# First-chunk step order and weight-split waits in the QKV projection phase

A Trainium2 kernel in raw Bass, reviewed for correctness before it was run.

## The reference

~~~python
import numpy as np
import jax
import jax.numpy as jnp
def _softmax(x, axis=-1):
    return jax.nn.softmax(x, axis=axis)
def _gelu(x):
    return jax.nn.gelu(x, approximate=True)
def _silu(x):
    return jax.nn.silu(x)
def _sigmoid(x):
    return jax.nn.sigmoid(x)
def _layernorm(x, axis=-1, eps=1e-05):
    m = jnp.mean(x, axis=axis, keepdims=True)
    v = jnp.var(x, axis=axis, keepdims=True)
    return (x - m) / jnp.sqrt(v + eps)
def _scatter_add(tgt, idx, src, axis=0):
    return tgt.at[idx].add(src)
def _segment_sum(src, seg, n):
    return jax.ops.segment_sum(src, seg, n)
kernel_name = 'mk_xattn_seq_d1_seqx_r2_3eac05'
def setup_inputs(seed: int=0):
    np.random.seed(seed)
    _w = jnp.asarray
    def _rec_inputs():
        import jax
        import jax.numpy as jnp
        _rk = jax.random.key(seed)
        x = 7.22e-05 + 1 * jax.random.normal(jax.random.fold_in(_rk, 1), (4, 1024, 1024), jnp.float32)
        _lenS = 1024 - jax.random.randint(jax.random.fold_in(_rk, 7), (4,), 0, max(1, 1024 // 4) + 1, jnp.int32)
        _lenS2 = 1024 - jax.random.randint(jax.random.fold_in(_rk, 8), (4,), 0, max(1, 1024 // 4) + 1, jnp.int32)
        _ctx_2048P = jax.random.normal(jax.random.fold_in(_rk, 11), (4, 16, 1024), jnp.float32)
        _ctx_2048c = jax.random.dirichlet(jax.random.fold_in(_rk, 511), 0.3 * jnp.ones((16,), jnp.float32), (4, 1024))
        _ctx_2048t = jnp.einsum('bsk,bkd->bsd', _ctx_2048c, _ctx_2048P)
        _ctx_2048t = _ctx_2048t * jax.lax.rsqrt(jnp.mean(jnp.square(_ctx_2048t)) + 1e-12) * 0.953939
        ctx_2048 = 4.13588e-05 + 0.999923 * (_ctx_2048t + 0.3 * jax.random.normal(jax.random.fold_in(_rk, 611), (4, 1024, 1024), jnp.float32))
        _validS = jnp.arange(1024)[None, :] < _lenS[:, None]
        _validS2 = jnp.arange(1024)[None, :] < _lenS2[:, None]
        _causal = jnp.tril(jnp.ones((1024, 1024), dtype=bool))
        mask_Bx1xSxS2_ff0 = jnp.where(jnp.ones((4, 1, 1024, 1024), dtype=bool), 0.0, -1000000000.0).astype(jnp.float32)
        return (x, ctx_2048, mask_Bx1xSxS2_ff0)
    x, ctx_2048, mask_Bx1xSxS2_ff0 = _rec_inputs()
    def _L0_xattn_setup():
        import jax, jax.numpy as jnp
        import numpy as np
        H = 1024
        NH = 32
        KVH = 8
        HD = H // NH
        GROUPS = NH // KVH
        EPS = 1e-06
        B, L, S = (4, 512, 512)
        def _gqa_forward(hidden_state, encoder_hidden_state, encoder_attention_mask, Wq, bq, Wk, bk, Wv, bv, Wo, bo, gamma, beta):
            b, l, _ = hidden_state.shape
            s = encoder_hidden_state.shape[1]
            q = hidden_state @ Wq + bq
            k = encoder_hidden_state @ Wk + bk
            v = encoder_hidden_state @ Wv + bv
            q = q.reshape(b, l, KVH, GROUPS, HD).transpose(0, 2, 3, 1, 4)
            k = k.reshape(b, s, KVH, HD).transpose(0, 2, 1, 3)
            v = v.reshape(b, s, KVH, HD).transpose(0, 2, 1, 3)
            scale = 1.0 / jnp.sqrt(jnp.asarray(HD, q.dtype))
            scores = jnp.einsum('bkgld,bksd->bkgls', q, k) * scale
            scores = scores + encoder_attention_mask[:, :, None, :, :]
            attn = jax.nn.softmax(scores, axis=-1)
            out = jnp.einsum('bkgls,bksd->bkgld', attn, v)
            out = out.transpose(0, 3, 1, 2, 4).reshape(b, l, H)
            out = out @ Wo + bo
            x = out + hidden_state
            mu = jnp.mean(x, axis=-1, keepdims=True)
            var = jnp.var(x, axis=-1, keepdims=True)
            return (x - mu) * jax.lax.rsqrt(var + EPS) * gamma + beta
        key = jax.random.key(seed)
        ks = jax.random.split(key, 12)
        sd = 0.02
        return {'hidden_state': jax.random.normal(ks[0], (B, L, H), jnp.float32), 'encoder_hidden_state': jax.random.normal(ks[1], (B, S, H), jnp.float32), 'encoder_attention_mask': jnp.zeros((B, 1, L, S), jnp.float32), 'Wq': jax.random.normal(ks[2], (H, H), jnp.float32) * sd, 'bq': jnp.zeros((H,), jnp.float32), 'Wk': jax.random.normal(ks[3], (H, KVH * HD), jnp.float32) * sd, 'bk': jnp.zeros((KVH * HD,), jnp.float32), 'Wv': jax.random.normal(ks[4], (H, KVH * HD), jnp.float32) * sd, 'bv': jnp.zeros((KVH * HD,), jnp.float32), 'Wo': jax.random.normal(ks[5], (H, H), jnp.float32) * sd, 'bo': jnp.zeros((H,), jnp.float32), 'gamma': jnp.ones((H,), jnp.float32), 'beta': jnp.zeros((H,), jnp.float32)}
    _L0_xattn_all = _L0_xattn_setup()
    _L0_xattn_in = {k: v for k, v in _L0_xattn_all.items() if k in ('Wq', 'bq', 'Wk', 'bk', 'Wv', 'bv', 'Wo', 'bo', 'gamma', 'beta')}
    del _L0_xattn_all
    return {'x': x, 'ctx_2048': ctx_2048, 'mask_Bx1xSxS2_ff0': mask_Bx1xSxS2_ff0, 'L0_xattn_Wq': _L0_xattn_in['Wq'], 'L0_xattn_bq': _L0_xattn_in['bq'], 'L0_xattn_Wk': _L0_xattn_in['Wk'], 'L0_xattn_bk': _L0_xattn_in['bk'], 'L0_xattn_Wv': _L0_xattn_in['Wv'], 'L0_xattn_bv': _L0_xattn_in['bv'], 'L0_xattn_Wo': _L0_xattn_in['Wo'], 'L0_xattn_bo': _L0_xattn_in['bo'], 'L0_xattn_gamma': _L0_xattn_in['gamma'], 'L0_xattn_beta': _L0_xattn_in['beta']}
def reference(x, ctx_2048, mask_Bx1xSxS2_ff0, L0_xattn_Wq, L0_xattn_bq, L0_xattn_Wk, L0_xattn_bk, L0_xattn_Wv, L0_xattn_bv, L0_xattn_Wo, L0_xattn_bo, L0_xattn_gamma, L0_xattn_beta):
    import jax
    import jax.numpy as jnp
    def _L0_xattn_ref(hidden_state, encoder_hidden_state, encoder_attention_mask, Wq, bq, Wk, bk, Wv, bv, Wo, bo, gamma, beta):
        import jax, jax.numpy as jnp
        import numpy as np
        H = 1024
        NH = 32
        KVH = 8
        HD = H // NH
        GROUPS = NH // KVH
        EPS = 1e-06
        B, L, S = (4, 512, 512)
        def _gqa_forward(hidden_state, encoder_hidden_state, encoder_attention_mask, Wq, bq, Wk, bk, Wv, bv, Wo, bo, gamma, beta):
            b, l, _ = hidden_state.shape
            s = encoder_hidden_state.shape[1]
            q = hidden_state @ Wq + bq
            k = encoder_hidden_state @ Wk + bk
            v = encoder_hidden_state @ Wv + bv
            q = q.reshape(b, l, KVH, GROUPS, HD).transpose(0, 2, 3, 1, 4)
            k = k.reshape(b, s, KVH, HD).transpose(0, 2, 1, 3)
            v = v.reshape(b, s, KVH, HD).transpose(0, 2, 1, 3)
            scale = 1.0 / jnp.sqrt(jnp.asarray(HD, q.dtype))
            scores = jnp.einsum('bkgld,bksd->bkgls', q, k) * scale
            scores = scores + encoder_attention_mask[:, :, None, :, :]
            attn = jax.nn.softmax(scores, axis=-1)
            out = jnp.einsum('bkgls,bksd->bkgld', attn, v)
            out = out.transpose(0, 3, 1, 2, 4).reshape(b, l, H)
            out = out @ Wo + bo
            x = out + hidden_state
            mu = jnp.mean(x, axis=-1, keepdims=True)
            var = jnp.var(x, axis=-1, keepdims=True)
            return (x - mu) * jax.lax.rsqrt(var + EPS) * gamma + beta
        return _gqa_forward(hidden_state, encoder_hidden_state, encoder_attention_mask, Wq, bq, Wk, bk, Wv, bv, Wo, bo, gamma, beta)
    x = _L0_xattn_ref(x, ctx_2048, mask_Bx1xSxS2_ff0, L0_xattn_Wq, L0_xattn_bq, L0_xattn_Wk, L0_xattn_bk, L0_xattn_Wv, L0_xattn_bv, L0_xattn_Wo, L0_xattn_bo, L0_xattn_gamma, L0_xattn_beta)
    return x
_drawn_inputs = setup_inputs
def setup_inputs(seed=0):
    import zlib
    import numpy as np
    out = dict(_drawn_inputs(seed))
    spreads = {'L0_xattn_bq': (0.0, 0.8),
     'L0_xattn_bk': (0.0, 0.8),
     'L0_xattn_bv': (0.0, 0.1),
     'L0_xattn_bo': (0.0, 0.1),
     'L0_xattn_gamma': (1.0, 0.2),
     'L0_xattn_beta': (0.0, 0.1)}
    factors = {}
    for name, (base, spread) in spreads.items():
        noise = np.random.default_rng([zlib.crc32(name.encode()), seed]).standard_normal(out[name].shape)
        drawn = base * np.exp(spread * noise) if base else spread * noise
        out[name] = jnp.asarray(drawn.astype(out[name].dtype))
    for name, factor in factors.items():
        out[name] = (out[name] * factor).astype(out[name].dtype)
    return out
~~~

## The kernel before

This version passed the check below.

Parts that the change does not touch are left out, as marked.

~~~python
from contextlib import ExitStack
import concourse.bass as bass
from concourse import mybir
F32 = mybir.dt.float32
F32R = mybir.dt.float32r
BF16 = mybir.dt.bfloat16
I32 = mybir.dt.int32
ALU = mybir.AluOpType
ACT = mybir.ActivationFunctionType
AX = mybir.AxisListType
P = 128
B, L, H = 4, 1024, 1024
KVH, HEADS = 8, 4
D = H // (KVH * HEADS)
E = KVH * D
SCALE = float(D) ** -0.5
EPS = 1e-6
CH = 512
NCH = B * L // CH
HALVES = L // CH
CT = H // P
TT = CH // P
NG = B * KVH
ST = L // P
PAIRS = NG // 2
LOWEST = -3.4028234663852886e38
def wait(engine, semaphore, value):
    if not isinstance(value, int) or value > 0:
        engine.wait_ge(semaphore, value)
def wait_before(engine, semaphore, value, counter):
    wait(engine, semaphore, value)
    engine.sem_inc(counter, 1)
def f32(ap):
    return ap.bitcast(F32)
def project_qkv(nc, x, ctx_in, mask, wq, bq, wk, bk, wv, bv, ident_dram, scratch, flags):
    x_v = x.rearrange("b (n t p) c -> (b n) p t c", t=TT, p=P)
    c_v = ctx_in.rearrange("b (n t p) c -> (b n) p t c", t=TT, p=P)
    m_v = mask.rearrange("b o (n t p) s -> (b o n) p t s", t=TT, p=P)
    wq_v = wq.rearrange("(k p) n -> p k n", p=P)
    wk_v = wk.rearrange("(k p) n -> p k n", p=P)
    wv_v = wv.rearrange("(k p) n -> p k n", p=P)
    v_v = scratch["v"].rearrange("(i t p) e -> i t p e", t=TT, p=P)
    q_hi_v, q_lo_v = scratch["q_hi"], scratch["q_lo"]
    k_hi_v, k_lo_v = scratch["k_hi"], scratch["k_lo"]
    with ExitStack() as st:
        sb = lambda name, shape, dt: st.enter_context(nc.sbuf_tensor(name, shape, dt))
        sem = lambda name: st.enter_context(nc.semaphore(name))
        x_tok = sb("x_tok", [P, TT, H], F32)
        c_tok = sb("c_tok", [P, TT, H], F32)
        m_tok = sb("m_tok", [P, TT, H], F32)
        xT_hi, xT_lo = sb("xT_hi", [P, CT, CH], F32R), sb("xT_lo", [P, CT, CH], F32R)
        cT_hi, cT_lo = sb("cT_hi", [P, CT, CH], F32R), sb("cT_lo", [P, CT, CH], F32R)
        wq_hi, wq_lo = sb("wq_hi", [P, CT, H], F32R), sb("wq_lo", [P, CT, H], F32R)
        wk_hi, wk_lo = sb("wk_hi", [P, CT, E], F32R), sb("wk_lo", [P, CT, E], F32R)
        wv_hi, wv_lo = sb("wv_hi", [P, CT, E], F32R), sb("wv_lo", [P, CT, E], F32R)
        out_hi, out_lo = sb("qk_out_hi", [P, 2, CH], F32R), sb("qk_out_lo", [P, 2, CH], F32R)
        v_out = sb("v_out", [P, 2, E], F32)
        ident = sb("ident1", [P, P], F32)
        ones = sb("ones1", [P, P], F32)
        bq_c = sb("bq_c", [P, CT], F32)
        bk_c = sb("bk_c", [P, 2], F32)
        bks_c = sb("bks_c", [P, 2], F32)
        bv_r = sb("bv_r", [P, E], F32)
        absum = sb("absum", [P, NCH * TT], F32)
        bsum = sb("bsum", [P, B], F32)
        tr = [st.enter_context(nc.psum_tensor(f"tr{i}", [P, CH], F32)) for i in range(2)]
        pq = [st.enter_context(nc.psum_tensor(f"pq{i}", [P, CH], F32)) for i in range(4)]
        pkv = [st.enter_context(nc.psum_tensor(f"pkv{i}", [P, CH], F32)) for i in range(2)]
        x_loaded, c_loaded, m_loaded = sem("x_loaded"), sem("c_loaded"), sem("m_loaded")
        w_loaded = [sem(f"w_loaded{i}") for i in range(4)]
        x_first, ident_loaded, consts_loaded = sem("x_first"), sem("ident_loaded"), sem("consts_loaded")
        w_hi, w_lo = sem("w_hi"), sem("w_lo")
        tr_ready, tr_hi, tr_lo = sem("tr_ready"), sem("tr_hi"), sem("tr_lo")
        out_ready, hi_done, out_done = sem("out_ready"), sem("hi_done"), sem("out_done")
        qk_stored = [sem(f"qk_stored{i}") for i in range(2)]
        v_stored = [sem(f"v_stored{i}") for i in range(2)]
        mask_summed, small_done, flag_ready = sem("mask_summed"), sem("small_done"), sem("flag_ready")
        ones_set = sem("ones_set")
        T, OUT, QK, V = 2 * CT, 14, 10, 4
        tr_ctx = lambda i, k: CT + T * i + k
        tr_x = lambda i, k: T * i + k
        w_tok = [tok[:].rearrange("p t (h c) -> p (t h) c", c=CH) for tok in (m_tok, c_tok)]
        wkv = x_tok[:].rearrange("p t c -> p (t c)").rearrange("p (w k e) -> p w k e", w=2, e=E)
        W = 2 * CT
        def steps(first, last):
            behind = 3 if first else 0
            for m in range(CT + behind):
                if m >= behind:
                    yield "tc", m - behind
                if m < CT:
                    yield "q", m
            x_at = [(0, 1), (2, 3), (4, 5), (6,), (7,), ()]
            for n in range(6):
                yield ("k", n) if n < 2 else ("v", n - 2)
                if not last:
                    for k in x_at[n]:
                        yield "tx", k
        def iterations(engine, body):
            body(0, True, False)
            with engine.Fori(1, NCH - 1) as i:
                body(i, False, False)
            body(NCH - 1, False, True)
        block = st.enter_context(nc.Block())
        @block.sync
        def _(sp):
            half, low = H // 2, CT // 2
            sp.dma_start(ident[:], ident_dram).then_inc(ident_loaded, 16)
            sp.dma_start(x_tok[:, :, 0:half], x_v[0, :, :, 0:half]).then_inc(x_first, 16)
            sp.dma_start(x_tok[:, :, half:H], x_v[0, :, :, half:H]).then_inc(x_loaded, 16)
            sp.dma_start(w_tok[0][:, 0:low], wq_v[:, 0:low, 0:CH]).then_inc(w_loaded[0], 16)
            sp.dma_start(w_tok[0][:, low:CT], wq_v[:, low:CT, 0:CH]).then_inc(w_loaded[1], 16)
            sp.dma_start(w_tok[1], wq_v[:, :, CH:H]).then_inc(w_loaded[2], 16)
            sp.dma_start(bq_c[:], bq.rearrange("(m p) -> p m", p=P), allow_slow_non_contiguous=True).then_inc(consts_loaded, 16)
            sp.dma_start(bk_c[:], bk.rearrange("(m p) -> p m", p=P), allow_slow_non_contiguous=True).then_inc(consts_loaded, 16)
            sp.dma_start(bv_r[:], bv.partition_broadcast(P)).then_inc(consts_loaded, 16)
            sp.wait_ge(tr_ready, CT)
            sp.dma_start(wkv[:, 0], wk_v).then_inc(w_loaded[3], 16)
            sp.dma_start(wkv[:, 1], wv_v).then_inc(w_loaded[3], 16)
            sp.wait_ge(w_lo, CT)
            sp.dma_start(m_tok[:], m_v[0]).then_inc(m_loaded, 16)
            sp.wait_ge(w_lo, W)
            sp.dma_start(c_tok[:], c_v[0]).then_inc(c_loaded, 16)
            def body(i, first, last):
                def load_x():
                    src = x_v[bass.ds(i + 1, 1)].rearrange("o p t c -> (o p) t c")
                    sp.dma_start(x_tok[:], src).then_inc(x_loaded, 16)
                if not first and not last:
                    wait(sp, tr_ready, tr_x(i, CT))
                    load_x()
                for what, n in steps(first, last):
                    if what in "qk":
                        j = n if what == "q" else CT + n
                        wait(sp, out_done, OUT * i + j + 1)
                        hi, lo = (q_hi_v, q_lo_v) if what == "q" else (k_hi_v, k_lo_v)
                        for part, dram in ((out_hi, hi), (out_lo, lo)):
                            to = dram[bass.ds(i, 1), n] if what == "q" else dram[bass.ds(i, 1), n * P:(n + 1) * P]
                            sp.dma_start(to.rearrange("o p l -> (o p) l"), f32(part[:, j % 2])).then_inc(qk_stored[j % 2], 16)
                    if first and what == "q" and n == TT:
                        wait(sp, w_lo, W + 2)
                        load_x()
                    if what == "v":
                        wait(sp, out_done, OUT * i + QK + n + 1)
                        sp.dma_start(v_v[bass.ds(i, 1), n].rearrange("o p e -> (o p) e"), v_out[:, n % 2]).then_inc(v_stored[n % 2], 16)
                    if what == ("tc" if first else "q") and n == CT - 1 and not last:
                        wait(sp, tr_ready, tr_ctx(i, CT))
                        sp.dma_start(c_tok[:], c_v[bass.ds(i + 1, 1)].rearrange("o p t c -> (o p) t c")).then_inc(c_loaded, 16)
                    if what == "k" and n == 0 and not last:
                        wait(sp, mask_summed, TT * (i + 1))
                        sp.dma_start(m_tok[:], m_v[bass.ds(i + 1, 1)].rearrange("o p t c -> (o p) t c")).then_inc(m_loaded, 16)
            iterations(sp, body)
            for r in range(2):
                sp.wait_ge(qk_stored[r], NCH * QK // 2 * 32)
                sp.wait_ge(v_stored[r], NCH * V // 2 * 16)
        @block.tensor
        def _(pe):
            def transpose_tile(tok, at, k):
                wait(pe, tr_lo, at - 1)
                for t in range(TT):
                    last = nc.tensor.transpose(tr[k % 2][:, t * P:(t + 1) * P], tok[:, t, k * P:(k + 1) * P], ident[:])
                last.then_inc(tr_ready, 1)
            def product(bank, terms):
                for n, (a, b) in enumerate(terms):
                    last = nc.tensor.matmul(bank, a, b, start=n == 0, stop=n == len(terms) - 1)
                last.then_inc(out_ready, 1)
            pe.wait_ge(ident_loaded, 16)
            for k in range(CT):
                pe.wait_ge(x_first if k < CT // 2 else x_loaded, 16)
                transpose_tile(x_tok, k, k)
            def body(i, first, last):
                for what, n in steps(first, last):
                    if what == "tc":
                        if n == 0:
                            wait(pe, c_loaded, 16 * (i + 1))
                        transpose_tile(c_tok, tr_ctx(i, n), n)
                    if what == "tx":
                        if n == 0:
                            wait(pe, x_loaded, 16 * (i + 2))
                        transpose_tile(x_tok, tr_x(i + 1, n), n)
                    if what == "q":
                        if n == 0:
                            wait(pe, tr_lo, tr_x(i, CT))
                        if first and n % TT == 0:
                            wait(pe, w_lo, CT * (n // TT + 1))
                        wait(pe, out_done, OUT * i + n - 3 if n >= 4 else OUT * (i - 1) + n + 5)
                        cols = slice(n * P, (n + 1) * P)
                        product(pq[n % 4][:], [(w[:, k, cols], t[:, k]) for k in range(CT)
                                               for w, t in ((wq_hi, xT_hi), (wq_lo, xT_hi), (wq_hi, xT_lo))])
                    if what == "k":
                        if n == 0:
                            wait(pe, tr_lo, tr_ctx(i, CT))
                            if first:
                                wait(pe, w_lo, W + 2)
                        wait(pe, out_done, OUT * i + n - 1)
                        cols = slice(n * P, (n + 1) * P)
                        product(pkv[n % 2][:], [(w[:, k, cols], t[:, k]) for k in range(CT)
                                                for w, t in ((wk_hi, cT_hi), (wk_lo, cT_hi), (wk_hi, cT_lo))])
                    if what == "v":
                        wait(pe, out_done, OUT * i + CT + n + 1)
                        cols = slice(n * P, (n + 1) * P)
                        product(pkv[n % 2][:, 0:E], [(t[:, k, cols], w[:, k]) for k in range(CT)
                                                     for w, t in ((wv_hi, cT_hi), (wv_lo, cT_hi), (wv_hi, cT_lo))])
            iterations(pe, body)
            pe.wait_ge(ones_set, 1)
            pe.wait_ge(mask_summed, NCH * TT)
            nc.tensor.matmul(tr[0][:, 0:NCH * TT], ones[:], absum[:], start=True, stop=True).then_inc(flag_ready, 1)
        @block.scalar
        def _(act):
            def transposed(at, k, hi):
                wait(act, tr_ready, at + 1)
                nc.scalar.activation(hi[:, k], tr[k % 2][:], ACT.Copy).then_inc(tr_hi, 1)
            def split_wq(half, k):
                act.wait_ge(w_loaded[2 if half else k // (CT // 2)], 16)
                nc.scalar.activation(wq_hi[:, k, half * CH:(half + 1) * CH], w_tok[half][:, k], ACT.Copy).then_inc(w_hi, 1)
            low = CT // 2
            for k in range(low):
                transposed(k, k, xT_hi)
            for k in range(low):
                transposed(low + k, low + k, xT_hi)
                split_wq(0, k)
            for k in range(low, 2 * CT):
                split_wq(k // CT, k % CT)
            act.wait_ge(consts_loaded, 48)
            def split_wkv():
                act.wait_ge(w_loaded[3], 32)
                nc.scalar.activation(wk_hi[:], wkv[:, 0], ACT.Copy, scale=SCALE).then_inc(w_hi, 1)
                nc.scalar.activation(wv_hi[:], wkv[:, 1], ACT.Copy).then_inc(w_hi, 1)
                act.wait_ge(small_done, 1)
            def body(i, first, last):
                for what, n in steps(first, last):
                    if what == "tc":
                        if n == 0:
                            wait(act, out_ready, OUT * i)
                        transposed(tr_ctx(i, n), n, cT_hi)
                    if what == "tx":
                        if n == 0:
                            wait(act, out_ready, OUT * i + CT)
                        transposed(tr_x(i + 1, n), n, xT_hi)
                    if what in "qk":
                        j = n if what == "q" else CT + n
                        bank, bias = (pq[n % 4], bq_c) if what == "q" else (pkv[n % 2], bks_c)
                        wait(act, out_ready, OUT * i + j + 1)
                        wait(act, qk_stored[j % 2], 32 * (QK // 2 * i + j // 2))
                        nc.scalar.activation(out_hi[:, j % 2], bank[:], ACT.Identity, bias=bias[:, n:n + 1]).then_inc(hi_done, 1)
                        if first and what == "q" and n == TT:
                            split_wkv()
            iterations(act, body)
        @block.vector
        def _(dve):
            def transposed(at, k, hi, lo):
                wait(dve, tr_hi, at + 1)
                nc.vector.tensor_tensor(lo[:, k], tr[k % 2][:], f32(hi[:, k]), ALU.subtract).then_inc(tr_lo, 1)
            def split_wq(half, k):
                cols = slice(half * CH, (half + 1) * CH)
                dve.wait_ge(w_hi, CT * half + k + 1)
                nc.vector.tensor_tensor(wq_lo[:, k, cols], w_tok[half][:, k], f32(wq_hi[:, k, cols]), ALU.subtract).then_inc(w_lo, 1)
            nc.vector.memset(ones[:], 1.0).then_inc(ones_set, 1)
            low = CT // 2
            for k in range(low):
                transposed(k, k, xT_hi, xT_lo)
            for k in range(low):
                transposed(low + k, low + k, xT_hi, xT_lo)
                split_wq(0, k)
            for k in range(low, 2 * CT):
                split_wq(k // CT, k % CT)
            dve.wait_ge(consts_loaded, 48)
            nc.vector.tensor_scalar(bks_c[:], bk_c[:], SCALE, None, ALU.mult).then_inc(small_done, 1)
            dve.wait_ge(small_done, 1)
            def split_wkv():
                dve.wait_ge(w_hi, W + 1)
                nc.vector.scalar_tensor_tensor(wk_lo[:], wkv[:, 0], SCALE, f32(wk_hi[:]), ALU.mult, ALU.subtract).then_inc(w_lo, 1)
                dve.wait_ge(w_hi, W + 2)
                nc.vector.tensor_tensor(wv_lo[:], wkv[:, 1], f32(wv_hi[:]), ALU.subtract).then_inc(w_lo, 1)
            def body(i, first, last):
                for what, n in steps(first, last):
                    if what == "tc":
                        transposed(tr_ctx(i, n), n, cT_hi, cT_lo)
                    if what == "tx":
                        transposed(tr_x(i + 1, n), n, xT_hi, xT_lo)
                    if what in "qk":
                        j = n if what == "q" else CT + n
                        bank, bias = (pq[n % 4], bq_c) if what == "q" else (pkv[n % 2], bks_c)
                        wait(dve, hi_done, QK * i + j + 1)
                        nc.vector.scalar_tensor_tensor(out_lo[:, j % 2], bank[:], bias[:, n:n + 1], f32(out_hi[:, j % 2]),
                                                       ALU.add, ALU.subtract).then_inc(out_done, 1)
                        if first and what == "q" and n == TT:
                            split_wkv()
                    if what == "v":
                        wait(dve, out_ready, OUT * i + QK + n + 1)
                        wait(dve, v_stored[n % 2], 16 * (V // 2 * i + n // 2))
                        nc.vector.tensor_tensor(v_out[:, n % 2], pkv[n % 2][:, 0:E], bv_r[:], ALU.add).then_inc(out_done, 1)
                    if what == "q" and n >= TT:
                        t = n - TT
                        wait(dve, m_loaded, 16 * (i + 1))
                        nc.vector.tensor_reduce(absum[:, bass.ds(TT * i + t, 1)], m_tok[:, t], AX.X, ALU.add,
                                                apply_absolute_value=True).then_inc(mask_summed, 1)
            iterations(dve, body)
            dve.wait_ge(flag_ready, 1)
            parts = tr[0][:, 0:NCH * TT].rearrange("p (b h) -> p b h", h=HALVES * TT)
            nc.vector.tensor_reduce(bsum[:], parts, AX.X, ALU.add).then_inc(small_done, 1)
            dve.wait_ge(small_done, 2)
            per_batch = PAIRS // B
            nc.vector.tensor_scalar(flags[:].rearrange("p (b r) -> p b r", r=per_batch),
                                    bsum[:].unsqueeze(2).to_broadcast([P, B, per_batch]),
                                    0.0, None, ALU.not_equal).then_inc(small_done, 1)
            dve.wait_ge(small_done, 3)
def attend(nc, mask, ident_dram, scratch, flags):
    q_hi_v = scratch["q_hi"].rearrange("i g (h d) l -> i g d h l", d=D)
    q_lo_v = scratch["q_lo"].rearrange("i g (h d) l -> i g d h l", d=D)
    k_v = {part: scratch[part].rearrange("(b f) e s -> b e f s", f=HALVES) for part in ("k_hi", "k_lo")}
    v_v = scratch["v"].rearrange("(b t p) e -> b p t e", t=ST, p=P)
    o_v = scratch["o"]
    mask_v = mask.rearrange("b o (t p) s -> t (b o) p s", p=P)
    R3 = 3 * D
    R = R3 + 2
    NX = NG * HALVES
    QT = ST // HALVES
    ROWS = QT * HEADS
    ADDS = 5
    PAIR_AT, SUMS_AT, NORM_AT, TURN_AT = 0, 2, 4, 5
    ROWS_AT = (2, 2, 2, 3, 1, 2, 2, 2)
    LEAD = sum(ROWS_AT[NORM_AT:])
    with ExitStack() as st:
        sb = lambda name, shape, dt: st.enter_context(nc.sbuf_tensor(name, shape, dt))
        ps = lambda name, shape: st.enter_context(nc.psum_tensor(name, shape, F32))
        sem = lambda name: st.enter_context(nc.semaphore(name))
        q_st = [sb(f"q_st{i}", [P, HEADS, CH], F32R) for i in range(4)]
        k_max = [sb(f"k_max{u}", [P, L], F32R) for u in range(2)]
        k_exp = [sb(f"k_exp{u}", [P, L], F32R) for u in range(2)]
        v_sb = [sb(f"v_sb{u}", [P, ST, D], F32) for u in range(2)]
        mask_q = sb("mask_q", [P, ST, L], F32)
        mask_k = sb("mask_k", [P, ST, L], F32)
        probs = sb("probs", [P, ST, HEADS, CH], F32)
        key_sum = [sb(f"key_sum{f}", [P, HEADS * CH], F32) for f in range(HALVES)]
        pair_sum = sb("pair_sum", [P, HEADS * CH], F32)
        sums_t, recip_row = sb("sums_t", [P, CH], F32), sb("recip_row", [P, CH // D], F32)
        recip, o_raw, o_n = sb("recip", [P, CH], F32), sb("o_raw", [P, CH], F32), sb("o_n", [P, CH], F32)
        junk = sb("junk", [P, 2, L], BF16)
        row_max = sb("row_max", [P, HALVES, ROWS], F32)
        neg_max = sb("neg_max", [P, P // ROWS, ROWS], F32R)
        neg_max_t = sb("neg_max_t", [2 * ROWS, P], F32)
        ones = sb("ones2", [P, D], F32)
        ident = sb("ident2", [P, P], F32)
        sc_q = [ps(f"sc_q{i}", [P, L]) for i in range(2)]
        sc_k = [ps(f"sc_k{i}", [P, CH]) for i in range(2)]
        out_ps = ps("out_ps", [P, CH])
        misc = ps("misc", [P, CH])
        consts_loaded, consts_set = sem("consts2_loaded"), sem("consts2_set")
        mask_loaded = [sem(f"mask_loaded{t}") for t in range(ST)]
        q_loaded = [sem(f"q_loaded{i}") for i in range(4)]
        km_loaded = [sem(f"km_loaded{u}") for u in range(2)]
        kv_loaded = [sem(f"kv_loaded{u}") for u in range(2)]
        nm_loaded = [sem(f"nm_loaded{i}") for i in range(4)]
        q_scored, q_maxed, seen = sem("q_scored"), sem("q_maxed"), sem("seen2")
        k_scored, k_masked, exp_done = sem("k_scored"), sem("k_masked"), sem("exp_done")
        pv_done, key_added, pair_added = sem("pv_done"), sem("key_added"), sem("pair_added")
        sums_done, raw_out, sums_read, out_ready = sem("sums_done"), sem("raw_out"), sem("sums_read"), sem("o_ready")
        max_split, max_turned, max_ready, o_stored = sem("max_split"), sem("max_turned"), sem("max_ready"), sem("o_stored")
        mk_turned, mk_ready = sem("mk_turned"), sem("mk_ready")
        chain, norm = sem("max_chain"), sem("norm_chain")
        EXPS = HEADS * ST
# ... lines 361 to 375 left out
        def _(sp):
# ... lines 377 to 419 left out
            def body(it):
                first, last = isinstance(it, int) and it == 0, isinstance(it, int) and it > 0
                for j in range(4):
                    x, _, _ = place(it, j)
# ... lines 424 to 432 left out
                    if not (last and j == 3):
                        store_max(it, j + 1)
                    if not (first and j == 0):
                        store_o(it, j - 1)
                    if f == 0 and not last:
                        wait(sp, q_maxed, ROWS * (x + 2))
                        load_k(n + 2, k_max[u], km_loaded[u])
                    if j in (1, 2) and not first and not last:
                        with sp.If((it % (PAIRS // B)) == PAIRS // B - 1):
                            wait(sp, q_maxed, ROWS * (x + 2))
# ... lines 443 to 448 left out
        def _(pool):
            def body(it):
                for j in range(4):
# ... lines 452 to 454 left out
                    for k in range(ADDS):
                        wait(pool, exp_done, EXPS * x + HEADS * (k + 2))
                        if k == 0:
                            wait(pool, sums_done, x - 1)
                        else:
                            wait(pool, key_added, ADDS * x + k)
                        nc.gpsimd.tensor_tensor(total, flat(0) if k == 0 else total, flat(k + 1), ALU.add).then_inc(key_added, 1)
            fours(pool, body)
        @block.tensor
        def _(pe):
# ... lines 465 to 494 left out
            def sum_keys(x, f, part):
                if part == 0:
                    wait(pe, pair_added, 2 * (x + 1))
                    if not (isinstance(x, int) and x == NX - 1):
                        wait(pe, max_ready, x + 2)
                else:
                    wait(pe, key_added, ADDS * (x + 1))
                src = key_sum[f] if part else pair_sum
                for h in range(HEADS):
                    last = nc.tensor.matmul(misc[h * D:(h + 1) * D], ones[:], src[:, h * CH:(h + 1) * CH], start=part == 0,
# ... lines 505 to 522 left out
            def body(it):
                first = isinstance(it, int) and it == 0
                has_mask = pe.value_load(flags[0:1, bass.ds(it, 1)], min_val=0, max_val=1)
                with pe.If(has_mask != 0):
# ... lines 527 to 532 left out
                for j in range(4):
                    x, i, turn = place(it, j)
                    for s in range(ST):
# ... lines 536 to 544 left out
                        if s > 0:
                            times_v(it, j, s - 1)
                        elif not (first and j == 0):
                            times_v(it, j - 1, ST - 1)
                        for d, r in rows[:-2]:
# ... lines 550 to 552 left out
                        for d, r in rows[-2:-1]:
                            score_q(it, j + d, r)
                        if SUMS_AT <= s < SUMS_AT + 2 and not (first and j == 0):
                            sum_keys(x - 1, (j - 1) % 2, s - SUMS_AT)
                        for d, r in rows[-1:]:
# ... lines 558 to 564 left out
        def _(act):
            def exponentials(it, j, s, h, masked):
                x, _, _ = place(it, j)
                if h == 0 and not (isinstance(it, int) and it == 0 and j == 0):
# ... lines 569 to 571 left out
                    elif s == ADDS + 1:
                        wait(act, pair_added, 2 * x)
                wait(act, k_masked if masked else k_scored, EXPS * x + HEADS * s + h + 1)
                nc.scalar.activation(probs[:, s, h], sc_k[h % 2][:], ACT.Exp).then_inc(exp_done, 1)
            def read_out(x):
# ... lines 577 to 586 left out
            def halves(it, masked):
                first = isinstance(it, int) and it == 0
                for j in range(4):
                    x, _, _ = place(it, j)
                    for s in range(ST):
                        for h in range(HEADS):
                            exponentials(it, j, s, h, masked)
                            if s == 0 and h == 2 and not (first and j == 0):
                                read_out(x - 1)
                            if s == TURN_AT and h == 0 and follows(it, j):
                                read_max(it, j + 1)
            def body(it):
# ... lines 599 to 606 left out
                with act.Else():
                    wait(act, mk_ready, 2 * ST * it)
                    act.sem_inc(mk_ready, 2 * ST)
                    halves(it, False)
            fours(act, body)
            read_out(NX - 1)
        @block.vector
        def _(dve):
# ... lines 615 to 661 left out
            def halves(it, masked):
                first = isinstance(it, int) and it == 0
                for j in range(4):
                    x, _, _ = place(it, j)
                    for s in range(ST):
                        rows = ahead(it, j, s)
                        if masked:
                            for h in range(HEADS):
                                add_mask(x, j, s, h)
                        if s == NORM_AT and not (first and j == 0):
                            invert(x - 1)
                        if PAIR_AT <= s < PAIR_AT + 2 and not (first and j == 0):
                            add_pair(x - 1, s - PAIR_AT)
                        for d, r in rows:
                            maximum(it, j + d, r)
                            if r == ROWS - 1:
                                split_max(x + d, (j + d) % 2)
                        if s == NORM_AT and not (first and j == 0):
                            scale_out(x - 1)
            def body(it):
# ... lines 682 to 685 left out
                with dve.Else():
                    wait(dve, k_masked, 4 * EXPS * it)
                    dve.sem_inc(k_masked, 4 * EXPS)
                    halves(it, False)
            fours(dve, body)
            add_pair(NX - 1, 0)
# ... lines 692 to 694 left out
def project_out(nc, x, wo, bo, gamma, beta, scratch, out):
# ... lines 696 to 699 left out
    STATS = nc.vector.BN_STATS_DIM
    NC = H // CH
    with ExitStack() as st:
        sb = lambda name, shape, dt: st.enter_context(nc.sbuf_tensor(name, shape, dt))
        sem = lambda name: st.enter_context(nc.semaphore(name))
# ... lines 705 to 715 left out
        acc = [st.enter_context(nc.psum_tensor(f"acc{i}", [P, H], F32)) for i in range(TT)]
# ... lines 717 to 721 left out
        x_loaded = [sem(f"xr_loaded{i}") for i in range(2)]
        w_hi, w_lo, x_biased, consts_set = sem("wo_hi_done"), sem("wo_lo_done"), sem("x_biased"), sem("consts3_set")
        o_hi, o_lo = sem("o_hi"), sem("o_lo")
        projected, summed, measured, rooted = sem("projected"), sem("summed"), sem("measured"), sem("rooted")
# ... lines 726 to 728 left out
        Q, QK = 4, CT // 4
        def pieces(c, t):
            if isinstance(c, int) and c == 0:
                return range(Q) if t == 0 else ()
            return () if isinstance(c, int) and c == NCH - 1 else ((), (0,), (1,), (2, 3))[t]
        block = st.enter_context(nc.Block())
        @block.sync
        def _(sp):
# ... lines 737 to 750 left out
            for i in range(2):
                sp.wait_ge(w_lo, CT * (i + 1))
                load_x(i, i)
            def body(it, last):
# ... lines 755 to 766 left out
            with sp.Fori(0, NCH // 2 - 1) as it:
                body(it, False)
            body(NCH // 2 - 1, True)
            for r in range(2):
                sp.wait_ge(stored[r], 16 * NCH * TT // 2)
        @block.tensor
        def _(pe):
            def terms(bank, r, g, t, cols):
                tok = slice(t * P, (t + 1) * P)
                for n, (a, w) in enumerate(((oT_hi[r], wo_hi), (oT_hi[r], wo_lo), (oT_lo[r], wo_hi))):
                    last = nc.tensor.matmul(bank, a[:, g, tok], w[:, g, cols], start=g == 0 and n == 0, stop=g == CT - 1 and n == 2)
                return last
            cols = slice(0, CH)
            for g in range(CT):
                pe.wait_ge(w_lo, g + 1)
                pe.wait_ge(o_lo, g // QK + 1)
                for t in range(TT):
                    terms(acc[t][:, cols], 0, g, t, cols)
            pe.wait_ge(w_lo, NC * CT)
            for t in range(TT):
                for g in range(CT):
                    last = terms(acc[t][:, CH:H], 0, g, t, slice(CH, H))
                last.then_inc(projected, 1)
            def chunk(c, r):
                for t in range(TT):
# ... lines 792 to 794 left out
                    for n in range(NC):
                        cols = slice(n * CH, (n + 1) * CH)
                        for g in range(CT):
                            last = terms(acc[t][:, cols], r, g, t, cols)
                    last.then_inc(projected, 1)
            chunk(1, 1)
# ... lines 801 to 804 left out
        def _(act):
            def split_wo(n, k):
                act.wait_ge(w2_loaded if n else w_loaded[k // 2], 16)
                nc.scalar.activation(wo_hi[:, k, n * CH:(n + 1) * CH], w_raw[n][:, k], ACT.Copy).then_inc(w_hi, 1)
            def split_hi(c, r, j):
# ... lines 810 to 819 left out
            def body(it, last):
                for r in range(2):
                    c = 2 * it + r
                    for t in range(TT):
# ... lines 824 to 833 left out
                        nc.scalar.activation(z[:, t % 2], y[:, t % 2], ACT.Identity, scale=rstd[:, t % 2:t % 2 + 1],
                                             bias=shift[:, t % 2:t % 2 + 1]).then_inc(scaled, 1)
            body(0, False)
            with act.Fori(1, NCH // 2 - 1) as it:
                body(it, False)
            body(NCH // 2 - 1, True)
        @block.gpsimd
# ... lines 841 to 852 left out
        def _(dve):
            nc.vector.memset(eps[:], EPS).then_inc(consts_set, 1)
            def split_wo(n, k):
                cols = slice(n * CH, (n + 1) * CH)
                dve.wait_ge(w_hi, CT * n + k + 1)
                nc.vector.tensor_tensor(wo_lo[:, k, cols], w_raw[n][:, k], f32(wo_hi[:, k, cols]), ALU.subtract).then_inc(w_lo, 1)
            def split_lo(c, r, j):
                flat = lambda a: a[:, QK * j:QK * (j + 1)].rearrange("p g l -> p (g l)")
# ... lines 861 to 908 left out
_INS = ["x", "ctx_2048", "mask_Bx1xSxS2_ff0", "L0_xattn_Wq", "L0_xattn_bq", "L0_xattn_Wk", "L0_xattn_bk", "L0_xattn_Wv",
        "L0_xattn_bv", "L0_xattn_Wo", "L0_xattn_bo", "L0_xattn_gamma", "L0_xattn_beta"]
def cross_attention(nc, x, context, mask, wq, bq, wk, bk, wv, bv, wo, bo, gamma, beta, ident, out):
    dram = lambda name, shape: nc.dram_tensor(name, shape, F32, kind="Internal").ap()
# ... lines 913 to 915 left out
    with nc.sbuf_tensor("flags", [P, PAIRS], I32) as flags:
# ... lines 917 to 919 left out
def kernel(**inputs):
    import numpy as _np
    import concourse.bacc as _bacc
    from concourse.bass_utils import run_bass_kernel_spmd as _run
    nc = _bacc.Bacc("TRN2", target_bir_lowering=False, num_devices=1, dynamic_dma_scratch_size=1024)
    arrays = {f"in_{name}": _np.ascontiguousarray(inputs[name]) for name in _INS}
    arrays["in_identity"] = _np.eye(P, dtype=_np.float32)
    args = [nc.dram_tensor(name, a.shape, mybir.dt.from_np(a.dtype), kind="ExternalInput").ap() for name, a in arrays.items()]
    out = nc.dram_tensor("out_0", (B, L, H), F32, kind="ExternalOutput").ap()
# ... lines 929 to 932 left out
~~~

## The change

The change shortens the start of `project_qkv`. The first query product no longer waits for the whole left half of Wq to be split into high and low parts. It takes each k-slice as its split finishes, through a `splitting` mode in `product`. The first chunk's context transposes move behind the first four query products, two per remaining query step, so the tensor engine does not wait on the late context load. Later chunks keep their order.

~~~diff
--- before.py
+++ after.py
@@ -82,14 +82,13 @@
         w_tok = [tok[:].rearrange("p t (h c) -> p (t h) c", c=CH) for tok in (m_tok, c_tok)]
         wkv = x_tok[:].rearrange("p t c -> p (t c)").rearrange("p (w k e) -> p w k e", w=2, e=E)
         W = 2 * CT
         def steps(first, last):
-            behind = 3 if first else 0
-            for m in range(CT + behind):
-                if m >= behind:
-                    yield "tc", m - behind
-                if m < CT:
-                    yield "q", m
+            for m in range(CT):
+                for k in ((2 * m - CT, 2 * m - CT + 1) if first else (m,)):
+                    if k >= 0:
+                        yield "tc", k
+                yield "q", m
             x_at = [(0, 1), (2, 3), (4, 5), (6,), (7,), ()]
             for n in range(6):
                 yield ("k", n) if n < 2 else ("v", n - 2)
                 if not last:
@@ -157,10 +156,12 @@
                 wait(pe, tr_lo, at - 1)
                 for t in range(TT):
                     last = nc.tensor.transpose(tr[k % 2][:, t * P:(t + 1) * P], tok[:, t, k * P:(k + 1) * P], ident[:])
                 last.then_inc(tr_ready, 1)
-            def product(bank, terms):
+            def product(bank, terms, splitting=False):
                 for n, (a, b) in enumerate(terms):
+                    if splitting and n % 3 == 0:
+                        pe.wait_ge(w_lo, n // 3 + 1)
                     last = nc.tensor.matmul(bank, a, b, start=n == 0, stop=n == len(terms) - 1)
                 last.then_inc(out_ready, 1)
             pe.wait_ge(ident_loaded, 16)
             for k in range(CT):
@@ -178,14 +179,15 @@
                         transpose_tile(x_tok, tr_x(i + 1, n), n)
                     if what == "q":
                         if n == 0:
                             wait(pe, tr_lo, tr_x(i, CT))
-                        if first and n % TT == 0:
-                            wait(pe, w_lo, CT * (n // TT + 1))
+                        if first and n == TT:
+                            wait(pe, w_lo, W)
                         wait(pe, out_done, OUT * i + n - 3 if n >= 4 else OUT * (i - 1) + n + 5)
                         cols = slice(n * P, (n + 1) * P)
                         product(pq[n % 4][:], [(w[:, k, cols], t[:, k]) for k in range(CT)
-                                               for w, t in ((wq_hi, xT_hi), (wq_lo, xT_hi), (wq_hi, xT_lo))])
+                                               for w, t in ((wq_hi, xT_hi), (wq_lo, xT_hi), (wq_hi, xT_lo))],
+                                splitting=first and n == 0)
                     if what == "k":
                         if n == 0:
                             wait(pe, tr_lo, tr_ctx(i, CT))
                             if first:
~~~

## The check

The check is the build for the chip, then a run in the instruction-level simulator with its race detector on. The run must end, and the outputs must be finite and agree with the reference within bounds. The ways it can end:

A. it passes
B. a data race: two accesses to the same memory (SBUF, PSUM or DRAM) that nothing orders, a PSUM bank conflict among them
C. a semaphore race: a wait that different increments can meet, or an increment or clear that is not ordered with a wait and can change what the wait sees
D. deadlock or hang: instructions wait on each other for ever, whether the build finds the cycle, the simulator stops, or the run times out
E. NaN or inf turns up in an output or on the way
F. wrong values: finite, but they differ from the reference by more than the check allows
G. a read of memory that was never written or still holds another tile's data, or an access out of bounds
H. the build refuses the kernel: no space, an operand or instruction that the hardware rules do not allow, or a check of the builder such as low-precision accumulation
I. the chip stops the program with an error

## The review, before the run

**New step order.** With `first`, `(2 * m - CT, 2 * m - CT + 1)` gives negative k for m = 0..3. It then gives pairs (0,1), (2,3), (4,5), (6,7) for m = 4..7. The order is q0 q1 q2 q3, tc0 tc1 q4, tc2 tc3 q5, tc4 tc5 q6, tc6 tc7 q7. Each of the eight tc and q steps appears once. With `first` false the tuple is `(m,)`, the same tc m, q m order as before. All four engines walk the same generator.

**Weight slices against q0 (least trusted place).** `terms` is k-major with three products per k, so `n // 3 + 1` is k + 1.
- DVE increments `w_lo` in the order half 0, k = 0..7, then half 1, k = 0..7. A value of k + 1 therefore means `wq_lo[:, k, 0:512]` is written.
- DVE first waited `w_hi` at `CT * half + k + 1`, so ACT's `wq_hi` slice is ordered too.
- q0 ends having waited for 8. q1..q3 read columns 128..511 of the same half and need nothing more.
- q4 waits for `W` = 16, as before.
- Concurrent split writes land in other k rows or in columns 512..1023, disjoint from what PE reads.
- `xT_hi` and `xT_lo` are covered by `tr_lo >= 8` at n == 0.
- The waits inside the accumulation group are harmless: `start` and `stop` are unchanged and nothing else writes `pq[0]` meanwhile.

**Transpose banks.** Context tile k has `at` = 8 + k and waits `tr_lo >= at - 1`, so the previous user of `tr[k % 2]` has been read by DVE. DVE waited `tr_hi`, so ACT has read it too. Two transposes in a row use the two banks. The third, tc2, needs `tr_lo >= 9`, which is DVE's tc0.

**Deadlock trace, chunk 0.**
- PE tc0 waits `c_loaded`. SP issues that load in its prelude after `w_lo >= 16`, which ACT and DVE reach before their bodies.
- PE tc4 needs `tr_lo >= 11`, DVE's tc2, which follows q4, `split_wkv` and a mask reduction on DVE. q4 is already issued on PE. ACT's q4 needs `qk_stored[0] >= 64`, the stores of q0 and q2. `w_loaded[3]` and `m_loaded` come from prelude loads.
- SP after q4 waits `w_lo >= 18`. ACT and DVE do `split_wkv` right after q4, before tc2, with no need of SP's later stores.
- SP waits `tr_ready >= 16` at tc7, now before the q7 store. PE tc7 needs `tr_lo >= 14`, DVE's tc5, which precedes q6. ACT's q6 needs 96 on `qk_stored[0]` (q0, q2, q4) and its q7 needs 96 on `qk_stored[1]` (q1, q3, q5). All these stores precede SP's wait.
- k0 needs 128 on `qk_stored[0]`; q6 is stored before that wait. k1 needs q7, stored after the wait clears.

**Reused input buffers.** `c_tok` is reloaded only after `tr_ready >= 16`, the last context transpose of chunk 0. The test for "tc" with n == 7 still fires exactly once. `x_tok` is overwritten only after `w_lo >= 18`, when both engines have read `wkv`. `m_tok` is unchanged.

**Projection banks.** The q, k, v order is unchanged, so `out_done` numbering holds. q4..q7 wait for 1..4, freeing `pq[0..3]`. The low-numbered waits with i = 0 are negative and skipped. `pkv` rules are untouched.

**cT tiles.** PE does not read them before k0, which waits `tr_lo >= 16` and `w_lo >= 18`. In chunk 1 ACT still waits `out_ready >= 14` before overwriting.

**Semaphore totals.** `tr_ready`, `tr_hi`, `tr_lo`, `out_ready` and `out_done` receive the same counts per chunk, so the loop formulas with T = 16 and OUT = 14 stay right. `w_lo` has one producer, DVE, so the smaller thresholds are unambiguous.

**Build and numerics.** There are no new tensors, dtypes, shapes or semaphores. `product` closes over `pe`, and `first` and `n` are Python values. The summation order is identical.

Chances: A 94%, B 2%, C 1%, D 2%, E 0%, F 0.5%, G 0%, H 0.5%, I 0%.

Forecast: A

## The result

The version passed the check.

## Which parts matter

Each of these was run through the same check:

- the change without its part at lines 86 to 91 (from `behind = 3 if first else 0`) of the kernel before: passed the check
- the change without its part at lines 182 to 183 (from `if first and n % TT == 0:`) of the kernel before: passed the check

## Why

The version passed. Two runs help isolate it. Without the part at lines 86 to 91 the old step order runs with the slice-by-slice waits, and it passed. Without the part at lines 182 to 183, query product q0 waits for `w_lo >= 8` before its group, so the in-group waits are already met and the new order stands alone; that passed too. Neither part depends on the other. No run removes the `product` part by itself.

**Weight slices in q0.** `terms` holds three products per k, so `pe.wait_ge(w_lo, n // 3 + 1)` with `n % 3 == 0` asks for k + 1 before slice k. DVE alone increments `w_lo`, half 0 first with k rising, so k + 1 means `wq_lo[:, k, 0:512]` is written. DVE had waited on `w_hi` at `CT * half + k + 1`, which carries ACT's high part along.
- Writing `n // 3` would promise only the slices below k. Slices 0 to 2 would still be covered by `tr_lo >= 8`, as the third point shows, but slices 3 to 7 would not: a race, or a read of unwritten memory (not run).
- Enabling the same waits for q4 would promise nothing about its columns, because they ask for 1 to 8 and those columns need 9 to 16 (not run).
- Taking the new `n == TT` condition without the in-group waits would leave q0 with only `wait(pe, tr_lo, tr_x(i, CT))`. DVE's last x transpose comes before `split_wq(0, 3)` in program order, so `tr_lo >= 8` implies only `w_lo >= 3` (not run).

**The right half of Wq.** q4 reads columns from 512 on and waits `w_lo >= W`. A second ordering covers it: PE meets tc0 before q4 and waits `c_loaded`, and SP issues that load after `sp.wait_ge(w_lo, W)`. So the explicit wait looks redundant. Neither run removes it, since the older condition also waits for 16 at q4.

**Transposes in pairs.** The order for the first chunk is q0 to q3, tc0 tc1 q4, tc2 tc3 q5, tc4 tc5 q6, tc6 tc7 q7. `wait(pe, tr_lo, at - 1)` protects `tr[k % 2]` whatever the spacing: tc2 has `at` = 10 and waits for 9, which is DVE's tc0. A guard that counted query steps instead would have had to be recounted.

**SP's place in the new order.** SP now waits `tr_ready >= 16` at tc7 before it stores q7; before, q7 was stored first. PE's tc7 needs `tr_lo >= 14`, DVE's tc5, which sits before q6 on DVE. ACT's q6 and q7 each need 96 on their store semaphore, that is the stores of q0, q2, q4 and of q1, q3, q5, all before SP's wait. The first step to need the q7 store is k1, on ACT, and PE reaches k1 after tc7. Had ACT needed the q7 store to finish tc5, SP and ACT would have blocked each other.

**Counts.** Each step occurs as often per chunk as before, so `T` = 16 and `OUT` = 14 hold for every later trip. `first` is false there and `(m,)` gives the old order.

The evidence does not settle whether the start became faster, nor whether the q4 wait can go.

## On a chip

The pass gives no chip timing, so whether the waits inside q0 shorten the start there is open. The Trainium skill's "TensorE: Matmul & The Clock Gate" says that an idle gap beyond roughly 3.4 µs can return the array to half rate, so a stall between slices could cost some of the gain.

## The review in hindsight

The forecast was right. The deciding step was converting `n // 3 + 1` into a promise about one named slice: k-major terms, one producer of `w_lo`, half 0 before half 1, and `w_hi` carried along through DVE. The second was following SP to its `tr_ready >= 16` wait, now ahead of the q7 store, and checking with numbers (14, 96, 96, 128) that nothing before tc7 needs that store.

One small omission: "q4 waits for `W` = 16, as before" treats that wait as the guard for the right half. The code also orders it through `c_loaded`, because SP loads `c_tok` after `sp.wait_ge(w_lo, W)` and tc0 precedes q4, as it already did in the old order. This does not alter the verdict. By reading, the in-group waits are load-bearing for q0, while the one at q4 looks redundant; no run removes either.

## What to carry to other kernels

When one large wait becomes several small ones, write down what each count promises: one producer, its increment order, and the loop order of the consumer must all agree. When a shared step generator is reordered, re-walk every engine that follows it, above all a DMA queue whose blocking wait may now stand ahead of a store that another engine needs. The bank guard tied to a running tile number, here `at - 1`, held when the spacing of steps changed; elsewhere, check that the order of the tiles and the number of banks are unchanged too.
